# A change to a kernel

A Trainium2 kernel in raw Bass. Each change is traced through the code before it is run; then its result is given, and at the end why.

## The inputs

From the reference program:

~~~python
kernel_name = 'mk_macaron_d2_jaxref_r8_792da3'
~~~

The reference program's inputs, by name, type and shape:

~~~text
L0_attn_x: float32 [1, 2048, 128]
L0_attn_wq: float32 [128, 128]
L0_attn_wk: float32 [128, 128]
L0_attn_wv: float32 [128, 128]
L0_attn_wo: float32 [128, 128]
L0_attn_bo: float32 [128]
L0_ffn_Wr: float32 [8, 128]
L0_ffn_W1: float32 [8, 128, 512]
L0_ffn_b1: float32 [8, 512]
L0_ffn_Wo: float32 [512, 128]
L0_ffn_bo: float32 [128]
L0_ffn_gamma: float32 [128]
L0_ffn_beta: float32 [128]
L1_attn_W: float32 [384, 128]
L1_attn_b: float32 [384]
L1_ffn_W1: float32 [512, 128]
L1_ffn_b1: float32 [512]
L1_ffn_W2: float32 [128, 512]
L1_ffn_b2: float32 [128]
~~~

## The kernel

This version passes the check below. Parts that the changes do not touch are left out, as marked.

~~~python
from contextlib import ExitStack
import concourse.bass as bass
from concourse import mybir
F32 = mybir.dt.float32
BF16 = mybir.dt.bfloat16
F16 = mybir.dt.float16
I32 = mybir.dt.int32
ALU = mybir.AluOpType
ACT = mybir.ActivationFunctionType
AX = mybir.AxisListType
P = 128
T = 2048
# ... lines 13 to 16 left out
BPC = CH // P
# ... lines 18 to 25 left out
X_SCALE = 4096.0
NEG = -1.0e30
# ... lines 28 to 35 left out
class Chain:
    def __init__(self, semaphore):
        self.semaphore, self.count = semaphore, 0
    def on(self, engine):
        self.engine = engine
        return self
    def __call__(self, instruction):
        instruction.then_inc(self.semaphore, 1)
        self.count += 1
        return instruction
    def wait(self):
        if self.count:
            self.engine.wait_ge(self.semaphore, self.count)
def macaron_layers(nc, x_in, wq, wk, wv, wo, bo, wr, w1, b1, wo2, bo2, gamma, beta,
                   aw, ab, fw1, fb1, fw2, fb2, out):
    stack = ExitStack()
    names = [0]
    buffers = {}
    def sb(name, shape, dt=F32):
        if name not in buffers:
            buffers[name] = stack.enter_context(nc.sbuf_tensor(name, shape, dt))
        return buffers[name]
    def sem(name):
        names[0] += 1
        return stack.enter_context(nc.semaphore(f"{name}_{names[0]}"))
    with stack:
        blk = stack.enter_context(nc.Block())
        psum = stack.enter_context(nc.psum_tensor("psum", [P, 8, CH], F32))
        x_res = sb("x_res", [P, NB, D])
        ident = sb("ident", [P, P])
        ident_bf = sb("ident_bf", [P, P], BF16)
        causal_add = sb("causal_add", [P, CH])
        later_keys = sb("later_keys", [P, P], BF16)
        ones_mat = sb("ones_mat", [P, P])
        xn = sb("xn", [P, NB, D])
        xn_t = sb("xn_t", [P, T])
        hidden = sb("hidden", [P, 2, HT, CH])
        parts = sb("parts", [P, 8 * 2 * CH], F16)
        x_plus = sb("x_plus", [P, NB, D])
        q_slots = sb("q_slots", [P, NG, T], F16)
        k_slots = sb("k_slots", [P, NG, T], F16)
        exp_scale = sb("exp_scale", [P, 2])
        v_aug = sb("v_aug", [P, NB, H, DH + 1])
        w_qkv0 = sb("w_qkv0", [P, 3, D])
        w_qkv1 = sb("w_qkv1", [P, 3, D])
        wo_sb = sb("wo_sb", [P, D])
        bo_bc = sb("bo_bc", [P, D])
        bv_bc = sb("bv_bc", [P, D])
        bias_cols = sb("bias_cols", [P, 2 + HT])
        qk_bias, fb1_col = bias_cols[:, 0:2], bias_cols[:, 2:2 + HT]
        wr_t = sb("wr_t", [P, E])
        w1_parts = sb("w1_parts", [P, E, 2, HID], F16)
        w1_scale = sb("w1_scale", [P, 1])
        unscale = sb("unscale", [P, 1])
        b1_parts = sb("b1_parts", [NPART * E, HID], BF16)
        wo2_sb = sb("wo2_sb", [P, HT, D])
        bo2_bc = sb("bo2_bc", [P, D])
        gamma_half = sb("gamma_half", [P, D])
        beta_half = sb("beta_half", [P, D])
        rank = sb("rank", [P, E])
        tw1_t = sb("tw1_t", [P, HT, P], F16)
        tw2_t = sb("tw2_t", [P, HT, D])
        fb2_half = sb("fb2_half", [P, D])
        dve_chain = Chain(sem("dve_own"))
        slot_dram = [nc.dram_tensor(f"{n}_rows", [H, TERMS + 1, DH, T], F16, kind="Internal").ap() for n in ("q", "k")]
# ... lines 101 to 117 left out
        def norm_rstd(dve, own, s, eps, b0, n):
# ... lines 119 to 121 left out
            own(dve.tensor_scalar(t.bitcast(I32), v.bitcast(I32), 1, None, ALU.arith_shift_right))
            own.wait()
            own(dve.tensor_scalar(r.bitcast(I32), t.bitcast(I32), -1.0, float(0x5F3759DF), ALU.mult, ALU.add))
# ... lines 125 to 137 left out
        class Norms:
            def __init__(self, name, order):
                self.ready, self.order = sem(name), order
# ... lines 141 to 147 left out
        class Projection:
            V_BANK = 3
            def __init__(self, w_qkv, biased, norms, order):
                self.w_qkv, self.biased, self.norms, self.order = w_qkv, biased, norms, order
                self.xnt_psum, self.xnt_ready = sem("xnt_psum"), sem("xnt_ready")
                self.proj_done, self.hi_ready, self.lo_ready = sem("proj_done"), sem("hi_ready"), sem("lo_ready")
                self.v_psum, self.v_ready = sem("v_psum"), sem("v_ready")
# ... lines 155 to 218 left out
        def expert_layer(first, order, given, norms, next_norms, released=None, following=None):
# ... lines 220 to 231 left out
            xnt_psum, xhi_ready, xnt_ready = sem("xnt_psum"), sem("xhi_ready"), sem("xnt_ready")
            xlo_ready = sem("xlo_ready")
            logits_done, onehot_ready = sem("logits_done"), sem("onehot_ready")
            oht_psum, oht_ready = sem("oht_psum"), sem("oht_ready")
            mask_psum, mask_ready, xmask_ready = sem("mask_psum"), sem("mask_ready"), sem("xmask_ready")
            expert_mm, experts_done = sem("expert_mm"), sem("experts_done")
            gelu_done, down_done, y_ready = sem("gelu_done"), sem("down_done"), sem("y_ready")
            pool_pre = sem("pool_pre")
            if first:
                x_loaded = [sem(f"x_loaded{n}") for n in range(2)]
                w1_loaded = [sem(f"w1_loaded{n}") for n in range(2)]
                router_loaded, later_loaded = sem("router_loaded"), sem("later_loaded")
                N_LATER = 16
                masks_zeroed, masks_done, slots_set = sem("masks_zeroed"), sem("masks_done"), sem("slots_set")
                wmax_ready, wmax_turned, wmax_one, wmax_all = sem("wmax_ready"), sem("wmax_turned"), sem("wmax_one"), sem("wmax_all")
                wr_turned, wr_ready, w1_split = sem("wr_turned"), sem("wr_ready"), sem("w1_split")
                b1_split_ready, b1_moved = sem("b1_split_ready"), sem("b1_moved")
                sums_ready, total_ready, tern_ready, tern_turned, tern_copied = (
                    sem("sums_ready"), sem("total_ready"), sem("tern_ready"), sem("tern_turned"), sem("tern_copied"))
# ... lines 251 to 275 left out
                qk_max_ready, qk_max_turned, qk_diag_ready, qk_max_all = (
                    sem("qk_max_ready"), sem("qk_max_turned"), sem("qk_diag_ready"), sem("qk_max_all"))
                rest_rows_stored, qk_scaled = sem("rest_rows_stored"), sem("qk_scaled")
# ... lines 279 to 314 left out
            def _(pe):
# ... lines 316 to 330 left out
                def choices(n):
                    pe.wait_ge(onehot_ready, n + 1)
                    bank = psum[0:NPART * E, PREP_BANK, 0:CH // 2].bitcast(BF16)
                    for i in range(BPC):
                        last = pe.transpose(bank[:, i * P:(i + 1) * P],
                                            onehot[:, n * BPC + i, :, :].rearrange("p r e -> p (r e)"), ident_bf[:, :])
                    last.then_inc(oht_psum, 1)
                def masks_of(k):
# ... lines 339 to 342 left out
                    for i in range(BPC):
                        last = pe.matmul(psum[:, MASK_BANKS + k % 2, i * P:(i + 1) * P],
                                         onehot[:, n * BPC + i, 0, e:e + 1].broadcast_to([P, P]), ident_bf[:, :],
# ... lines 346 to 350 left out
                    if first and n == 0:
                        pe.wait_ge(w1_split, e + 1)
                    for t in range(HT):
                        if e == 0 and n >= 1:
                            pe.wait_ge(gelu_done, HT * (n - 1) + t + 1)
                        for wp, xp in ((0, 0), (0, 1), (1, 0)):
                            last = pe.matmul(psum[:, t, :], w1_parts[:, e, wp, t * P:(t + 1) * P],
                                             x_mask[:, k % NX, xp, :], start=(e == 0 and (wp, xp) == (0, 0)),
                                             stop=False)
                    last.then_inc(expert_mm, 1)
                def biases(n):
                    pe.wait_ge(oht_ready, n + 1)
                    if first and n == 0:
                        pe.wait_ge(b1_moved, 16 * NPART)
                    for t in range(HT):
                        pe.matmul(psum[:, t, :], b1_parts[:, t * P:(t + 1) * P], onehot_t[:, n % 2, :],
                                  start=False, stop=True).then_inc(experts_done, 1)
                def down(n):
                    pe.wait_ge(gelu_done, HT * (n + 1))
                    if n >= 1:
                        pe.wait_ge(y_ready, n)
                    if first and n == 0:
                        pe.wait_ge(later_loaded, 16 * N_LATER)
                    if first and n == 2:
                        pe.wait_ge(tern_copied, 1)
                    for i in range(BPC):
                        for t in range(HT):
                            last = pe.matmul(psum[:, DOWN_BANK, i * D:(i + 1) * D],
                                             hidden[:, n % 2, t, i * P:(i + 1) * P], wo2_sb[:, t, :],
                                             start=(t == 0), stop=(t == HT - 1))
                    last.then_inc(down_done, 1)
                def weights_max():
                    pe.wait_ge(masks_done, 6)
                    pe.wait_ge(router_loaded, 32)
                    pe.transpose(psum[:, 1, 0:E], wr_in, ident[0:E, 0:E]).then_inc(wr_turned, 1)
                    transposes(0)
                    pe.wait_ge(wmax_ready, 1)
                    pe.transpose(psum[0:1, 0, 0:P], wmax_col[:, :], ident[:, :]).then_inc(wmax_turned, 1)
                    logits(0)
                    pe.wait_ge(wmax_one, 1)
                    pe.matmul(psum[:, 0, P:P + 1], ones_mat[0:1, :], wmax_row[:, :], start=True,
                              stop=True).then_inc(wmax_all, 1)
                def other_weights_a():
                    pe.wait_ge(oht_ready, 3)
                    pe.wait_ge(sums_ready, 2)
                    pe.matmul(psum[:, PREP_BANK, 0:2], ones_mat[:, :], abs_sum[:, :], start=True, stop=True)
                    pe.transpose(psum[:, PREP_BANK, 2:4 + HT], col_in, ident[0:2 + HT, 0:2 + HT])
                    for t in range(3):
                        last = pe.transpose(psum[:, PREP_BANK, (t + 1) * P:(t + 2) * P], aw_in[:, t, :], ident[:, :])
                    last.then_inc(total_ready, 1)
                def qk_scales(part):
                    if part == 0:
                        pe.wait_ge(tern_copied, 1)
                        pe.wait_ge(qk_max_ready, 1)
                        pe.transpose(psum[0:3, PREP_BANK, 0:P], qk_max[:, :], ident[:, :]).then_inc(qk_max_turned, 1)
                    else:
                        pe.wait_ge(qk_diag_ready, 1)
                        pe.matmul(psum[:, PREP_BANK, P:P + 3], ones_mat[0:3, :], qk_max_diag[:, :], start=True,
                                  stop=True).then_inc(qk_max_all, 1)
                def other_weights_b():
                    pe.wait_ge(tern_ready, 2)
                    pe.wait_ge(y_ready, 2)
                    pe.wait_ge(oht_ready, NCH)
                    for bank, m in ((PREP_BANK, 0), (DOWN_BANK, 1)):
                        for t in range(HT):
# ... lines 416 to 458 left out
            def _(act):
                def transposed(n):
# ... lines 461 to 464 left out
                    act.activation(x_parts[:, n % 2, 0, :], psum[:, PREP_BANK, :], ACT.Copy,
                                   scale=X_SCALE).then_inc(xhi_ready, 1)
# ... lines 467 to 471 left out
                    act.copy(onehot_t[:, n % 2, :],
                             psum[0:NPART * E, PREP_BANK, 0:CH // 2].bitcast(BF16)).then_inc(oht_ready, 1)
                def gelus(n):
                    for t in range(HT):
                        act.wait_ge(experts_done, n * HT + t + 1)
                        if n >= 2:
                            act.wait_ge(down_done, n - 1)
                        act.activation(hidden[:, n % 2, t, :], psum[:, t, :], ACT.Gelu,
                                       scale=unscale[:, 0:1]).then_inc(gelu_done, 1)
                transposed(0)
                choices(0)
                for k in range(NCH * E):
                    act.wait_ge(mask_psum, k + 1)
                    if k >= NX:
                        act.wait_ge(xmask_ready, k - NX + 1)
                    act.copy(mask_sb[:, k % NX, :], psum[:, MASK_BANKS + k % 2, :]).then_inc(mask_ready, 1)
                    n, e = divmod(k, E)
                    if e == AHEAD_E and n + 1 < NCH:
                        transposed(n + 1)
                    if e == 3 + AHEAD_E and n + 1 < NCH:
                        choices(n + 1)
                    if e == AHEAD_E - 1 and n >= 1:
                        gelus(n - 1)
                if following:
                    following.high_parts(act, 0)
                gelus(NCH - 1)
            @blk.gpsimd
            def _(pool):
                if first:
                    pool.memset(ident[:, :], 0.0).then_inc(masks_zeroed, 1)
                    pool.memset(ident_bf[:, :], 0.0).then_inc(masks_zeroed, 1)
                    pool.memset(causal_add[:, :], 0.0).then_inc(masks_zeroed, 1)
                    pool.memset(later_keys[:, :], 0.0).then_inc(masks_zeroed, 1)
                    pool.memset(ones_mat[:, :], 1.0).then_inc(masks_done, 1)
                    pool.wait_ge(masks_zeroed, 4)
                    pool.affine_select(out=ident[:, :], in_=ident[:, :], compare_op=ALU.not_equal, fill=1.0,
                                       base=0, pattern=[[-1, P]], channel_multiplier=1).then_inc(masks_done, 1)
                    pool.affine_select(out=ident_bf[:, :], in_=ident_bf[:, :], compare_op=ALU.not_equal, fill=1.0,
                                       base=0, pattern=[[-1, P]], channel_multiplier=1).then_inc(masks_done, 1)
                    pool.affine_select(out=causal_add[:, CH - P:CH], in_=causal_add[:, CH - P:CH],
                                       compare_op=ALU.is_ge, fill=NEG, base=0, pattern=[[-1, P]],
                                       channel_multiplier=1).then_inc(masks_done, 1)
                    pool.affine_select(out=later_keys[:, :], in_=later_keys[:, :], compare_op=ALU.is_ge, fill=NEG,
                                       base=0, pattern=[[1, P]], channel_multiplier=-1).then_inc(masks_done, 1)
                    pool.iota(rank[:, :], pattern=[[-1, E]], base=E, channel_multiplier=0,
                              allow_small_or_imprecise_dtypes=True).then_inc(masks_done, 1)
                    pool.memset(k_slots[:, 1, :].bitcast(I32), 0).then_inc(slots_set, 1)
                    pool.memset(k_slots[0:H * MAX_PARTS, 0, :], MAX_UNIT).then_inc(slots_set, 1)
                    pool.wait_ge(later_loaded, 16 * N_LATER)
                    pool.wait_ge(sums_ready, 2)
                for n in range(NCH):
                    lo, hi = order[n] * BPC, (order[n] + 1) * BPC
                    norms.wait(pool, order[n])
                    pool.tensor_tensor(x_plus[:, lo:hi, :], xn[:, lo:hi, :], bcast_blocks(bo2_bc, BPC),
                                       ALU.add).then_inc(pool_pre, 1)
                    pool.tensor_tensor(x_res[:, lo:hi, :], x_res[:, lo:hi, :], bcast_blocks(beta_half, BPC),
                                       ALU.add).then_inc(pool_pre, 1)
            @blk.vector
            def _(dve):
                own = dve_chain.on(dve)
                def normalise(n):
                    norms.make(dve, own, s1, order[n])
                def rest_of_x(n):
                    dve.wait_ge(xhi_ready, n + 1)
                    dve.wait_ge(xnt_ready, n + 1)
                    dve.scalar_tensor_tensor(out=x_parts[:, n % 2, 1, :], in0=xn_t[:, n * CH:(n + 1) * CH], scalar=X_SCALE,
                                             in1=x_parts[:, n % 2, 0, :], op0=ALU.mult,
                                             op1=ALU.subtract).then_inc(xlo_ready, 1)
                def choose(n):
                    def per_block(ap):
                        return ap.rearrange("p (b a) -> p b a", a=1).broadcast_to([P, BPC, E])
                    dve.wait_ge(logits_done, n + 1)
                    own(dve.tensor_copy(logit[:, :, :], psum[:, PREP_BANK, 0:BPC * E].rearrange("p (b e) -> p b e", e=E)))
                    own.wait()
                    own(dve.tensor_reduce(top[:, :], logit[:, :, :], axis=AX.X, op=ALU.max))
                    own.wait()
                    own(dve.tensor_tensor(tied[:, :, :], logit[:, :, :], per_block(top[:, :]), ALU.is_ge))
                    own.wait()
                    if first and n == 0:
                        dve.wait_ge(masks_done, 6)
                    rank_b = rank[:, :].rearrange("p (a e) -> p a e", a=1).broadcast_to([P, BPC, E])
                    own(dve.tensor_tensor(tied[:, :, :], tied[:, :, :], rank_b, ALU.mult))
                    own.wait()
                    own(dve.tensor_reduce(top[:, :], tied[:, :, :], axis=AX.X, op=ALU.max))
                    own.wait()
                    for r in range(NPART):
                        last = own(dve.tensor_tensor(onehot[:, n * BPC:(n + 1) * BPC, r, :], tied[:, :, :],
                                                     per_block(top[:, :]), ALU.is_equal)) if r < NPART - 1 else \
                            dve.tensor_tensor(onehot[:, n * BPC:(n + 1) * BPC, r, :], tied[:, :, :],
                                              per_block(top[:, :]), ALU.is_equal)
                    last.then_inc(onehot_ready, 1)
                def finish(n):
                    lo, hi = order[n] * BPC, (order[n] + 1) * BPC
                    dve.wait_ge(down_done, n + 1)
                    dve.wait_ge(pool_pre, 2 * (n + 1))
                    dve.tensor_tensor(y[:, lo:hi, :], psum[:, DOWN_BANK, :].rearrange("p (b d) -> p b d", d=D),
                                      x_plus[:, lo:hi, :], ALU.add).then_inc(y_ready, 1)
                    dve.wait_ge(y_ready, n + 1)
                    norm_stats(dve, own, s2, y, lo, BPC)
                    norm_rstd(dve, own, s2, 1e-12, lo, BPC)
                    for b in range(lo, hi):
                        own(norm_apply(dve, s2, xn, y, b))
                    own.wait()
                    own(dve.tensor_tensor(y[:, lo:hi, :], xn[:, lo:hi, :], bcast_blocks(gamma_half, BPC), ALU.mult))
                    own.wait()
                    own(dve.tensor_tensor(x_res[:, lo:hi, :], y[:, lo:hi, :], x_res[:, lo:hi, :], ALU.add))
                def next_norm(n):
                    next_norms.make(dve, own, s1, order[n])
                def scale_of_w1():
                    own(dve.memset(wmax[:, :], 0.0))
                    own.wait()
                    for half in range(2):
                        dve.wait_ge(w1_loaded[half], 16)
# ... lines 585 to 599 left out
                    own(dve.tensor_scalar(exponent[:, :].bitcast(I32), wmax_col[:, :].bitcast(I32), 23, None,
                                          ALU.arith_shift_right))
                    own.wait()
                    own(dve.tensor_scalar(w1_scale[:, :].bitcast(I32), exponent[:, :].bitcast(I32),
                                          -float(2 ** 23), float((127 + 127 + 14) * 2 ** 23), ALU.mult, ALU.add))
                    own(dve.tensor_scalar(unscale[:, :].bitcast(I32), exponent[:, :].bitcast(I32),
# ... lines 606 to 655 left out
                def qk_scales(part):
# ... lines 657 to 671 left out
                    else:
# ... lines 673 to 679 left out
                        own(dve.tensor_scalar(qk_exponent[:, :].bitcast(I32), qk_scale[:, :].bitcast(I32), 23, None,
                                              ALU.arith_shift_right))
                        own.wait()
                        own(dve.tensor_scalar(qk_scale[:, :].bitcast(I32), qk_exponent[:, :].bitcast(I32),
                                              -float(2 ** 23), float((127 + 127 + 11) * 2 ** 23), ALU.mult, ALU.add))
                        own(dve.tensor_scalar(qk_unscale[:, :].bitcast(I32), qk_exponent[:, :].bitcast(I32),
                                              float(2 ** 23), float(-11 * 2 ** 23), ALU.mult, ALU.add))
                        own.wait()
                        own(dve.scalar_tensor_tensor(out=exp_scale[:, :], in0=qk_unscale[:, :], scalar=SCALE,
                                                     in1=qk_unscale[:, :], op0=ALU.mult, op1=ALU.mult))
                        for layer, w in ((0, w_qkv0), (1, w_qkv1)):
                            own(dve.tensor_scalar(w[:, 0:2, :], w[:, 0:2, :], qk_scale[:, layer:layer + 1], None,
# ... lines 692 to 741 left out
        def ternary_layer(last_layer, order, given, norms, next_norms, released, following=None):
            s1 = NormScratch("norm")
            xnt_psum, hi_ready, lo_ready = sem("xnt_psum"), sem("hi_ready"), sem("lo_ready")
            x_parts = parts[:, 0:4 * CH].rearrange("p (n r t) -> p n r t", n=2, r=2)
            up_done, relu_done, down_done = sem("up_done"), sem("relu_done"), sem("down_done")
            pool_pre, x_ready, stored = sem("pool_pre"), sem("x_ready"), sem("stored")
# ... lines 748 to 788 left out
            def _(act):
                def features(n):
# ... lines 791 to 793 left out
                    act.activation(x_parts[:, n % 2, 0, :], psum[:, 4 + n % 2, :], ACT.Copy,
                                   scale=X_SCALE).then_inc(hi_ready, 1)
                features(0)
                for n in range(NCH):
                    for t in range(HT):
# ... lines 799 to 801 left out
                        act.activation(hidden[:, n % 2, t, :], psum[:, t, :], ACT.Relu,
                                       bias=fb1_col[:, t:t + 1], scale=1.0 / X_SCALE).then_inc(relu_done, 1)
# ... lines 804 to 868 left out
        def units_beside_quads():
            deadlines, quad_cost, unit_cost = [], [0], [0]
            for n, s in enumerate(STEPS):
# ... lines 872 to 888 left out
        TURNS = [t for s in STEPS[:AHEAD] for t in ((None, max_units_of(s)), (None, []))]
        units_left = [u for s in STEPS[AHEAD:] for u in max_units_of(s)]
        for q, count in zip([q for s in STEPS for q in quads_of(s)], units_beside_quads()):
            TURNS.append((q, units_left[:count]))
            units_left = units_left[count:]
        assert not units_left
        TURNS += [(None, [])] * 5
        def attention_layer(proj, layer, projected, given, next_norms, next_given, released):
            s1 = NormScratch("norm")
            ctx = xn
            NP = 4
            probs = hidden[:, :, :, :].rearrange("p a (b c) q -> p (a b) c q", c=2)
            out_t = xn_t[:, 0:2 * CH].rearrange("p (a q) -> p a q", a=2)
            ctx_t = parts[:, :].bitcast(F32)
            recip = sb("recip", [P, 2, BPC, G])
            junk = sb("junk", [P, 2, CH], BF16)
            part_max = sb("part_max", [P, 2, G, BPC, NCH])
            neg_max = sb("neg_max", [P, 2, G * BPC])
            nm_parts = sb("nm_parts", [G * BPC, 2, MAX_PARTS, P], F16)
            parts_stored = [sem(f"parts_stored{i}") for i in range(2)]
            q_landed = [sem(f"q_landed{n}") for n in range(NCH)]
            k_landed = [sem(f"k_landed{n}") for n in range(1, NCH)]
            def load_rows(engine, slots, m, n):
                cols = slice(n * CH, (n + 1) * CH)
                return engine.dma_start(slots[:, :, cols],
                                        slot_dram[m].rearrange("(g h) i d t -> (h i d) g t", h=G)[:, :, cols])
            def rows_of(h):
                return slice(SLOT * h, SLOT * (h + 1))
            ring_read, ring_full, o_bank_set = sem("ring_read"), sem("ring_full"), sem("o_bank_set")
            negmax_ready = sem("negmax_ready")
            negmax_landed = [sem(f"negmax_landed{i}") for i in range(4)]
            scores_done, exp_done, pv_done = sem("scores_done"), sem("exp_done"), sem("pv_done")
            out_copied = sem("out_copied")
            S_BANKS, O_BANK, RING_BANKS, RING = 0, 4, 5, 3
            LATE_NORM, LAST_PROJECTION = 1, 3
            step_no = {s: i for i, s in enumerate(STEPS)}
            quad_no = {q: i for i, q in enumerate(q for q, _ in TURNS if q)}
            diagonal = {q for q in quad_no if q[1] >= BPC * q[0][1]}
            def first_query(q):
                (_, c), j = q
                return max(0, j - BPC * c) * P
            def late_work():
                plan, ended_m, ended_q = [], [], []
                for q, units in TURNS:
                    m_now = [u[0] for u in units if u == max_units_of(u[0])[-1]]
                    q_now = [q[0]] if q and q[1] == BPC * (q[0][1] + 1) - 1 else []
                    plan.append((m_now, ended_m[-1] if ended_m else [], ended_q[-1] if ended_q else [],
                                 ended_q[-2] if len(ended_q) > 1 else []))
                    ended_m.append(m_now)
                    ended_q.append(q_now)
                return plan
            PLAN = late_work()
            idle = max(turn for turn, (_, turn_max, _, _) in enumerate(PLAN) if turn_max)
            tail, norm_turn = {}, {}
            for turn, (_, _, _, turn_out) in enumerate(PLAN):
                for g, c in turn_out:
                    if g == NG - 1:
                        if projected:
                            tail.setdefault(turn + 1, []).append(("turned", c))
                            tail.setdefault(turn + 2, []).append(("project", c))
                        if c in next_norms.order[:next_given]:
                            norm_turn[idle + 1 + 3 * (NCH - 1 - c)] = c
            RING_ITEMS, ring_no = [], {}
            for (_, units), (_, turn_max, _, turn_out) in zip(TURNS, PLAN):
                RING_ITEMS.append([("scores", u) for u in units] + [("max", s) for s in turn_max] +
                                  [("out", s) for s in turn_out])
                RING_ITEMS[-1] += tail.get(len(RING_ITEMS) - 1, [])
                for item in RING_ITEMS[-1]:
                    ring_no[item] = len(ring_no)
            last_unit = {s: max(n for item, n in ring_no.items() if item[0] == "scores" and item[1][0] == s)
                         for s in STEPS}
            @blk.tensor
            def _(pe):
                def score_tile(q, pr):
                    (g, c), j = q
                    n = quad_no[q]
                    off = first_query(q)
                    if j == 0 and pr == 0:
                        pe.wait_ge(negmax_landed[step_no[q[0]] % 4], 16 * MAX_PARTS * (step_no[q[0]] // 4 + 1))
                    tile = 2 * n + pr
                    if tile >= 2:
                        pe.wait_ge(exp_done, tile - 1)
                    for par in range(2):
                        rows = rows_of(2 * pr + par)
                        last = pe.matmul(psum[:, S_BANKS + 2 * (tile % 2) + par, off:CH],
                                         k_slots[rows, g, j * P:(j + 1) * P],
                                         q_slots[rows, g, c * CH + off:(c + 1) * CH],
                                         start=True, stop=q not in diagonal)
                    if q in diagonal:
                        for par in range(2):
                            last = pe.matmul(psum[:, S_BANKS + 2 * (tile % 2) + par, off:off + P],
                                             ident_bf[:, :], later_keys[:, :], start=False, stop=True)
                    last.then_inc(scores_done, 1)
                def values(q):
                    (g, c), j = q
                    n = quad_no[q]
                    off = first_query(q)
                    pe.wait_ge(exp_done, 2 * n + 2)
                    if j == 0:
                        pe.wait_ge(*((out_copied, step_no[q[0]]) if step_no[q[0]] else (o_bank_set, 1)))
                    for h in range(G):
                        last = pe.matmul(psum[VW * h:VW * h + DH + 1, O_BANK, off:CH],
                                         v_aug[:, j, G * g + h, :],
                                         probs[:, (2 * n + h // 2) % NP, h % 2, off:CH],
                                         start=(j == 0), stop=(j == BPC * (c + 1) - 1))
                    last.then_inc(pv_done, 1)
                def ring_item(item):
                    kind, what = item
                    n = ring_no[item]
                    bank = RING_BANKS + n % RING
                    if n >= RING:
                        pe.wait_ge(ring_read, n - RING + 1)
                    if kind == "scores":
                        (g, c), i, kc, h = what
                        if (g, i, kc, h) == (0, 0, 0, 0):
                            pe.wait_ge(q_landed[c], 16 if c else 16 * 2)
                            if c:
                                pe.wait_ge(k_landed[c - 1], 16)
                        w = CH if kc < c else (i + 1) * P
                        qb = BPC * c + i
                        last = pe.matmul(psum[:, bank, 0:w], q_slots[rows_of(h), g, qb * P:(qb + 1) * P],
                                         k_slots[rows_of(h), g, kc * CH:kc * CH + w], start=True, stop=True)
                    elif kind == "max":
                        k = step_no[what]
                        pe.wait_ge(negmax_ready, k + 1)
                        last = pe.transpose(psum[0:G * BPC, bank, 0:P], neg_max[:, k % 2, :], ident[:, :])
                    elif kind == "turned":
                        pe.wait_ge(ring_read, ring_no["out", (NG - 1, what)] + 1)
                        for i in range(BPC):
                            last = pe.transpose(psum[:, bank, i * P:(i + 1) * P], ctx[:, what * BPC + i, :], ident[:, :])
# ... lines 1019 to 1024 left out
                    else:
                        k = step_no[what]
                        pe.wait_ge(out_copied, k + 1)
# ... lines 1028 to 1030 left out
                    last.then_inc(ring_full, 1)
                for n in range(NCH - 1):
                    if n >= 1:
                        proj.queries_keys(pe, n)
                    if n + 1 < NCH - 1:
                        proj.transposes(pe, n + 1)
                    proj.values(pe, n)
                pe.wait_ge(*released)
                previous = None
                for turn, ((q, _), items) in enumerate(zip(TURNS, RING_ITEMS)):
                    if turn == LAST_PROJECTION:
                        proj.transposes(pe, NCH - 1)
                        proj.queries_keys(pe, NCH - 1)
                        proj.values(pe, NCH - 1)
                    if turn == LAST_PROJECTION + 1:
                        pe.wait_ge(proj.lo_ready, 2 * NCH)
                        pe.wait_ge(proj.v_ready, NCH)
                    cuts = [0, len(items) // 4, len(items) // 2 + len(items) // 4, len(items)]
                    if q:
                        score_tile(q, 0)
                    for item in items[cuts[0]:cuts[1]]:
                        ring_item(item)
                    if q:
                        score_tile(q, 1)
                    for item in items[cuts[1]:cuts[2]]:
                        ring_item(item)
                    if previous:
                        values(previous)
                    for item in items[cuts[2]:cuts[3]]:
                        ring_item(item)
                    previous = q
            @blk.scalar
            def _(act):
                for n in range(1, NCH):
                    proj.high_parts(act, n)
                for (q, _), (_, _, copy_out, _) in zip(TURNS, PLAN):
                    if q:
                        n = quad_no[q]
                        off = first_query(q)
                        for pr in range(2):
                            tile = 2 * n + pr
                            act.wait_ge(scores_done, tile + 1)
                            if tile >= NP:
                                act.wait_ge(pv_done, (tile - NP) // 2 + 1)
                            bank = S_BANKS + 2 * (tile % 2)
                            act.activation(probs[:, tile % NP, :, off:CH], psum[:, bank:bank + 2, off:CH],
                                           ACT.Exp, scale=exp_scale[:, layer:layer + 1]).then_inc(exp_done, 1)
                    for s in copy_out:
                        k = step_no[s]
                        last_quad = quad_no[(s, BPC * (s[1] + 1) - 1)]
                        act.wait_ge(pv_done, last_quad + 1)
                        if k >= 2:
                            act.wait_ge(ring_full, ring_no["out", STEPS[k - 2]] + 1)
                        act.copy(out_t[:, k % 2, :], psum[:, O_BANK, :]).then_inc(out_copied, 1)
            @blk.vector
            def _(dve):
                own = dve_chain.on(dve)
                dve.memset(psum[:, O_BANK, :], 0.0).then_inc(o_bank_set, 1)
                for n in range(NCH - 1):
                    if n >= 1:
                        proj.low_parts(dve, n)
                    proj.values_out(dve, n)
                junk_used = [0, 0]
                for turn, (items, (m_now, _, _, _)) in enumerate(zip(RING_ITEMS, PLAN)):
                    if turn == LATE_NORM:
                        for chunk in proj.norms.order[given:]:
                            proj.norms.make(dve, own, s1, chunk)
                    if turn == LAST_PROJECTION:
                        proj.low_parts(dve, NCH - 1)
                        proj.values_out(dve, NCH - 1)
                        dve.wait_ge(proj.xnt_psum, NCH)
                    for item in items:
                        kind, what = item
                        n = ring_no[item]
                        bank = RING_BANKS + n % RING
                        dve.wait_ge(ring_full, n + 1)
                        if kind == "scores":
                            s, i, kc, h = what
                            dst = part_max[:, step_no[s] % 2, h, i, kc:kc + 1]
# ... lines 1110 to 1112 left out
                            else:
# ... lines 1114 to 1116 left out
                                dve.tensor_tensor_reduce(out=junk[:, n % 2, 0:w], in0=psum[:, bank, 0:w],
                                                         in1=causal_add[:, CH - w:CH], scale=1.0,
# ... lines 1119 to 1137 left out
                            dve.scalar_tensor_tensor(out=nm_parts[:, k % 2, 1, :], in0=src, scalar=1.0 / MAX_UNIT,
                                                     in1=nm_parts[:, k % 2, 0, :], op0=ALU.mult,
                                                     op1=ALU.subtract).then_inc(ring_read, 1)
                            dve.wait_ge(ring_read, n + 1)
                        else:
                            (g, c), k = what, step_no[what]
                            rows = psum[:, bank, :].rearrange("p (b h w) -> p b h w", h=G, w=VW)
                            own(dve.reciprocal(recip[:, k % 2, :, :], rows[:, :, :, DH]))
                            own.wait()
                            r = recip[:, k % 2, :, :].rearrange("p b (h a) -> p b h a", a=1)
                            dst = ctx[:, c * BPC:(c + 1) * BPC, g * G * DH:(g + 1) * G * DH]
                            dve.tensor_tensor(dst.rearrange("p b (h d) -> p b h d", d=DH), rows[:, :, :, 0:DH],
                                              r.broadcast_to([P, BPC, G, DH]), ALU.mult).then_inc(ring_read, 1)
                            dve.wait_ge(ring_read, n + 1)
                            if g == NG - 1 and not projected:
                                rows = slice(c * BPC, (c + 1) * BPC)
                                own(dve.tensor_tensor(x_res[:, rows, :], ctx[:, rows, :], x_res[:, rows, :], ALU.add))
                    if turn in norm_turn:
                        next_norms.make(dve, own, s1, norm_turn[turn])
                    for s in m_now:
                        k = step_no[s]
                        dve.wait_ge(ring_read, last_unit[s] + 1)
                        if k >= 2:
                            dve.wait_ge(ring_full, ring_no["max", STEPS[k - 2]] + 1)
                        dve.tensor_reduce(neg_max[:, k % 2, :],
                                          part_max[:, k % 2, :, :, 0:s[1] + 1].rearrange("p h i c -> p (h i) c"),
                                          axis=AX.X, op=ALU.max, negate=True).then_inc(negmax_ready, 1)
            @blk.gpsimd
            def _(pool):
                for n in range(1, NCH):
                    pool.wait_ge(parts_stored[n % 2], 16 * 2 * TERMS * (n // 2 + 1))
                    load_rows(pool, k_slots, 1, proj.order[n]).then_inc(k_landed[proj.order[n] - 1], 16)
            @blk.sync
            def _(sp):
                def slots_of(n):
                    c = proj.order[n]
                    cols = slice(c * CH, (c + 1) * CH)
                    if n >= 2:
                        sp.wait_ge(parts_stored[n % 2], 16 * 2 * TERMS * (n // 2))
                    for m in range(2):
                        sp.wait_ge(proj.lo_ready, 2 * n + m + 1)
                        for i, r in enumerate((Q_PARTS, K_PARTS)[m]):
                            sp.dma_start(slot_dram[m][:, i, :, cols],
                                         proj.parts_of(n, m)[:, r, :]).then_inc(parts_stored[n % 2], 16)
                    sp.wait_ge(parts_stored[n % 2], 16 * 2 * TERMS * (n // 2 + 1))
                    load_rows(sp, q_slots, 0, c).then_inc(q_landed[c], 16)
                    if n == 0:
                        load_rows(sp, k_slots, 1, c).then_inc(q_landed[c], 16)
                for n in range(NCH - 1):
                    slots_of(n)
                for k, (g, c) in enumerate(STEPS):
                    if k == AHEAD:
                        slots_of(NCH - 1)
                    sp.wait_ge(ring_read, ring_no["max", STEPS[k]] + 1)
                    for r in range(MAX_PARTS):
                        sp.dma_start(q_slots[MAX_ROW + r::SLOT, g, c * CH:(c + 1) * CH],
                                     nm_parts[:, k % 2, r, :]).then_inc(negmax_landed[k % 4], 16)
                for i in range(4):
                    sp.wait_ge(negmax_landed[i], 16 * MAX_PARTS * len(STEPS[i::4]))
            return ring_read, len(ring_no)
        UP, DOWN = (0, 1, 2, 3), (3, 2, 1, 0)
        BETWEEN, TURNING = (3, 2, 0, 1), (0, 3, 1, 2)
        orders = (UP, UP, BETWEEN, TURNING, TURNING, DOWN)
        norms = [Norms(f"xn_ready{i}", order) for i, order in enumerate((UP, UP, BETWEEN, BETWEEN, TURNING, DOWN))]
# ... lines 1202 to 1227 left out
~~~

## The check

Each version is built for the chip and then run in the instruction-level simulator with its race detector on. The run must end, and the outputs must be finite and agree with the reference within bounds. A version can fail by a data race, a semaphore race, a deadlock, NaN or inf, wrong values, a read of memory that it has not written, or a refusal by the build. The simulator fills memory that was never written with NaN and refuses most reads of bytes that still belong to an earlier tile.

## Change 1, to the kernel above

~~~diff
--- before.py
+++ after.py
@@ -65,7 +65,6 @@
         ident = sb("ident", [P, P])
         ident_bf = sb("ident_bf", [P, P], BF16)
         causal_add = sb("causal_add", [P, CH])
-        later_keys = sb("later_keys", [P, P], BF16)
         ones_mat = sb("ones_mat", [P, P])
         xn = sb("xn", [P, NB, D])
         xn_t = sb("xn_t", [P, T])
@@ -380,7 +379,7 @@
                                              start=(t == 0), stop=(t == HT - 1))
                     last.then_inc(down_done, 1)
                 def weights_max():
-                    pe.wait_ge(masks_done, 6)
+                    pe.wait_ge(masks_done, 5)
                     pe.wait_ge(router_loaded, 32)
                     pe.transpose(psum[:, 1, 0:E], wr_in, ident[0:E, 0:E]).then_inc(wr_turned, 1)
                     transposes(0)
@@ -501,9 +500,8 @@
                     pool.memset(ident[:, :], 0.0).then_inc(masks_zeroed, 1)
                     pool.memset(ident_bf[:, :], 0.0).then_inc(masks_zeroed, 1)
                     pool.memset(causal_add[:, :], 0.0).then_inc(masks_zeroed, 1)
-                    pool.memset(later_keys[:, :], 0.0).then_inc(masks_zeroed, 1)
                     pool.memset(ones_mat[:, :], 1.0).then_inc(masks_done, 1)
-                    pool.wait_ge(masks_zeroed, 4)
+                    pool.wait_ge(masks_zeroed, 3)
                     pool.affine_select(out=ident[:, :], in_=ident[:, :], compare_op=ALU.not_equal, fill=1.0,
                                        base=0, pattern=[[-1, P]], channel_multiplier=1).then_inc(masks_done, 1)
                     pool.affine_select(out=ident_bf[:, :], in_=ident_bf[:, :], compare_op=ALU.not_equal, fill=1.0,
@@ -511,8 +509,6 @@
                     pool.affine_select(out=causal_add[:, CH - P:CH], in_=causal_add[:, CH - P:CH],
                                        compare_op=ALU.is_ge, fill=NEG, base=0, pattern=[[-1, P]],
                                        channel_multiplier=1).then_inc(masks_done, 1)
-                    pool.affine_select(out=later_keys[:, :], in_=later_keys[:, :], compare_op=ALU.is_ge, fill=NEG,
-                                       base=0, pattern=[[1, P]], channel_multiplier=-1).then_inc(masks_done, 1)
                     pool.iota(rank[:, :], pattern=[[-1, E]], base=E, channel_multiplier=0,
                               allow_small_or_imprecise_dtypes=True).then_inc(masks_done, 1)
                     pool.memset(k_slots[:, 1, :].bitcast(I32), 0).then_inc(slots_set, 1)
@@ -548,7 +544,7 @@
                     own(dve.tensor_tensor(tied[:, :, :], logit[:, :, :], per_block(top[:, :]), ALU.is_ge))
                     own.wait()
                     if first and n == 0:
-                        dve.wait_ge(masks_done, 6)
+                        dve.wait_ge(masks_done, 5)
                     rank_b = rank[:, :].rearrange("p (a e) -> p a e", a=1).broadcast_to([P, BPC, E])
                     own(dve.tensor_tensor(tied[:, :, :], tied[:, :, :], rank_b, ALU.mult))
                     own.wait()
@@ -918,12 +914,12 @@
             negmax_ready = sem("negmax_ready")
             negmax_landed = [sem(f"negmax_landed{i}") for i in range(4)]
             scores_done, exp_done, pv_done = sem("scores_done"), sem("exp_done"), sem("pv_done")
-            out_copied = sem("out_copied")
+            out_copied, later_zeroed = sem("out_copied"), sem("later_zeroed")
             S_BANKS, O_BANK, RING_BANKS, RING = 0, 4, 5, 3
             LATE_NORM, LAST_PROJECTION = 1, 3
             step_no = {s: i for i, s in enumerate(STEPS)}
             quad_no = {q: i for i, q in enumerate(q for q, _ in TURNS if q)}
-            diagonal = {q for q in quad_no if q[1] >= BPC * q[0][1]}
+            diagonal_no = {q: i for i, q in enumerate(q for q in quad_no if q[1] >= BPC * q[0][1])}
             def first_query(q):
                 (_, c), j = q
                 return max(0, j - BPC * c) * P
@@ -973,17 +969,15 @@
                         last = pe.matmul(psum[:, S_BANKS + 2 * (tile % 2) + par, off:CH],
                                          k_slots[rows, g, j * P:(j + 1) * P],
                                          q_slots[rows, g, c * CH + off:(c + 1) * CH],
-                                         start=True, stop=q not in diagonal)
-                    if q in diagonal:
-                        for par in range(2):
-                            last = pe.matmul(psum[:, S_BANKS + 2 * (tile % 2) + par, off:off + P],
-                                             ident_bf[:, :], later_keys[:, :], start=False, stop=True)
+                                         start=True, stop=True)
                     last.then_inc(scores_done, 1)
                 def values(q):
                     (g, c), j = q
                     n = quad_no[q]
                     off = first_query(q)
                     pe.wait_ge(exp_done, 2 * n + 2)
+                    if q in diagonal_no:
+                        pe.wait_ge(later_zeroed, 2 * (diagonal_no[q] + 1))
                     if j == 0:
                         pe.wait_ge(*((out_copied, step_no[q[0]]) if step_no[q[0]] else (o_bank_set, 1)))
                     for h in range(G):
@@ -1167,6 +1161,13 @@
                 for n in range(1, NCH):
                     pool.wait_ge(parts_stored[n % 2], 16 * 2 * TERMS * (n // 2 + 1))
                     load_rows(pool, k_slots, 1, proj.order[n]).then_inc(k_landed[proj.order[n] - 1], 16)
+                for q in diagonal_no:
+                    off = first_query(q)
+                    for tile in (2 * quad_no[q], 2 * quad_no[q] + 1):
+                        pool.wait_ge(exp_done, tile + 1)
+                        mine = probs[:, tile % NP, :, off:off + P]
+                        pool.affine_select(out=mine, in_=mine, compare_op=ALU.is_ge, fill=0.0, base=0,
+                                           pattern=[[0, 2], [1, P]], channel_multiplier=-1).then_inc(later_zeroed, 1)
             @blk.sync
             def _(sp):
                 def slots_of(n):
~~~

### Trace

1. The diff by hunk.
- Hunk 1 drops the SBUF tensor `later_keys`.
- Hunks 2 and 5 lower the PE and DVE waits on `masks_done` from 6 to 5.
- Hunk 3 drops the `later_keys` memset; `masks_zeroed` goes from 4 to 3.
- Hunk 4 drops the `later_keys` `affine_select` and its `masks_done` increment.
- Hunk 6 adds the semaphore `later_zeroed` and replaces `diagonal` with the numbering `diagonal_no`.
- Hunk 7 removes the mask matmuls into the score banks, makes every score matmul `stop=True`, and adds a `later_zeroed` wait in `values`.
- Hunk 8 adds Pool `affine_select`s in place on `probs`, waiting on `exp_done` and incrementing `later_zeroed`.

2. Mask counts. `masks_zeroed` now has three increments (`ident`, `ident_bf`, `causal_add`), matching the wait of 3. `masks_done` has `ones_mat`, `ident`, `ident_bf`, `causal_add` and the `iota` on `rank`, five in all. Both printed waits ask for the full five, so only all five meet them. `later_keys` appears in no other printed line. Lines left out could hold another wait on `masks_done`; they are not printed.

3. Removed block. It held no wait. `last.then_inc(scores_done, 1)` now sits on the `par` = 1 score matmul. Matmuls complete in program order on TensorE (the Trainium skill, TensorE: Matmul & The Clock Gate), so that increment covers both banks. Each score matmul is a complete group in its own bank.

4. Operands of the new instruction. `probs` is a view of `hidden`, fp32 in SBUF, which GpSimd may access. `mine` has shape [P, 2, P] and the pattern has counts 2 and P, which agree. The condition is column minus partition at or above 0. The partition is the key inside block j and the column is the query from `off`, so keys at or before the query are kept. The removed mask used the same pattern `[[1, P]]`, multiplier -1 and `is_ge`. The bytes are written by the Exp into `probs[:, tile % NP, :, off:CH]`, which contains `off:off + P`, and Pool waits `exp_done` >= tile + 1 before reading them.

5. Counts by hand. `UP = (0, 1, 2, 3)` gives NCH = 4, so CH = 512 and BPC = 4. Take a step with c = 0 as the first, so quads 0 to 3 are all diagonal. The order of `STEPS` is left out.
- Quad 0 has tiles 0 and 1 in slots 0 and 1, `off` = 0. Pool waits for `exp_done` 1 and 2, `later_zeroed` reaches 2, and `values` waits for 2.
- Quad 1 has tiles 2 and 3 in slots 2 and 3, `off` = 128, and `values` waits for 4.
- Quad 2 has tiles 4 and 5, back in slots 0 and 1. ACT waits `pv_done` >= (4 - 4)//2 + 1 = 1, so `values` of quad 0 is complete, and that followed `later_zeroed` >= 2. The Pool writes to slots 0 and 1 are ordered before the rewrite.
- A following step with c = 1 has j = 0 to 3 off the diagonal and j = 4 to 7 numbered 4 to 7, with waits 10, 12, 14 and 16. The last diagonal quad waits for the full total.

6. Can other increments meet the wait 2(d + 1)? The next pair, for quad n + 1, can be issued early, since `score_tile` of quad n + 1 precedes `values(previous)`. The GpSimd queue is strict FIFO per core (the Trainium skill, TensorE: Matmul & The Clock Gate) and an instruction completes once all eight cores finish (the Trainium skill, GPSIMD Engine Reference). So a later select cannot complete ahead of an earlier one. Neighbouring selects touch different slots, and each core handles only its own partitions, so the warning about cores running ahead does not apply.

7. Is there a cycle through Pool's order? Pool first runs three `load_rows`, and the last waits on `parts_stored` from `slots_of(3)`. That needs `proj.lo_ready` for chunk 3, produced at turn `LAST_PROJECTION` = 3, and SP's wait on the "max" items of the first `AHEAD` steps. The first 2·AHEAD turns hold no quad, and a "max" item comes one turn after its units end. If the last such item falls in the first quad's turn, its `ring_item` still precedes the first `values`, which comes one turn later. `AHEAD` is left out. With AHEAD >= 2 the first quad is at turn 4 or later, and turn 4 already waits `proj.lo_ready` >= 2·NCH. The printed lines show no cycle.

8. Values: the Exp now sees unmasked scores. Before, `later_keys` added NEG = -1e30 in PSUM for keys after the query, so the Exp gave 0 there. Now `act.activation(probs..., psum..., ACT.Exp, scale=exp_scale...)` reads the raw scores of those keys.

9. What is subtracted from them? The row maximum enters through `q_slots[MAX_ROW + r::SLOT, ...]` against the `MAX_UNIT` rows of `k_slots`. It comes from `part_max`, where the `tensor_tensor_reduce` adds `causal_add[:, CH - w:CH]` with w = (i + 1)·P for the diagonal chunk. The maximum therefore covers only allowed keys. A later key's score minus that maximum has no upper bound of 0.

10. Does the excess reach overflow? fp32 exp overflows above about 88.7. Query 0 has one allowed key and 127 later keys in its block, so the argument is positive whenever any later key scores higher than that one. The input scale is not printed. The kernel splits q and k into fp16 parts over `TERMS` products, scales them by measured maxima, and runs a separate pass for the exact maximum. That effort fits scores large enough that exp is unsafe without the true maximum. With such scores the gap exceeds 88.7 on some head and `probs` holds inf. An in-range result instead requires small scores.

11. Is the inf removed? The select replaces exactly those elements with 0.0 before `values` reads them (steps 4 and 5), and columns from `off + P` on have no later keys in block j. The final outputs would be right. The inf is still written by the Exp and read by the select as `in_`, and the check counts NaN or inf on the way as a failure.

12. Weighing. The counts, the slot reuse and the Pool order close on `later_zeroed`, `pv_done` and `exp_done`. The one fault followed through is the exp of unmasked later-key scores against a causal-only maximum. It does not depend on the schedule, only on the score range, which the printed lines suggest is large but do not state. If scores are small, the version passes, with the Pool write to `probs` as the riskiest access, closed by `pe.wait_ge(later_zeroed, 2 * (diagonal_no[q] + 1))`. The forecast is inf in `probs` at an early diagonal quad.

Verdict before the run: it produces NaN or inf (chance of passing: 42 in 100).

### Result

The version produced NaN or inf.

~~~text
NonfiniteError: dt.float32@psum_set:[[4096, 128], [1, 1024]]_acted has 150 nonfinite elements, 0.11444091796875%
~~~

## Trying a fix

Steps 8 to 10 found it. The pattern [[4096, 128], [1, 1024]] is two full PSUM banks, hence `off` = 0, read by the Exp; 150 of 131072 results are nonfinite, the stated 0.1144 per cent. Exp arguments need a bound before evaluation; ACT can supply it alone.

~~~diff
--- before.py
+++ after.py
@@ -96,5 +96,7 @@
         tw2_t = sb("tw2_t", [P, HT, D])
         fb2_half = sb("fb2_half", [P, D])
+        neg_exp_scale = sb("neg_exp_scale", [P, 2])
         dve_chain = Chain(sem("dve_own"))
+        act_chain = Chain(sem("act_own"))
         slot_dram = [nc.dram_tensor(f"{n}_rows", [H, TERMS + 1, DH, T], F16, kind="Internal").ap() for n in ("q", "k")]
         x_dram = x_in[0].rearrange("(b p) d -> p b d", p=P)
@@ -682,4 +684,6 @@
                                               float(2 ** 23), float(-11 * 2 ** 23), ALU.mult, ALU.add))
                         own.wait()
+                        own(dve.scalar_tensor_tensor(out=neg_exp_scale[:, :], in0=qk_unscale[:, :], scalar=-SCALE,
+                                                     in1=qk_unscale[:, :], op0=ALU.mult, op1=ALU.mult))
                         own(dve.scalar_tensor_tensor(out=exp_scale[:, :], in0=qk_unscale[:, :], scalar=SCALE,
                                                      in1=qk_unscale[:, :], op0=ALU.mult, op1=ALU.mult))
@@ -1068,6 +1072,12 @@
                                 act.wait_ge(pv_done, (tile - NP) // 2 + 1)
                             bank = S_BANKS + 2 * (tile % 2)
-                            act.activation(probs[:, tile % NP, :, off:CH], psum[:, bank:bank + 2, off:CH],
-                                           ACT.Exp, scale=exp_scale[:, layer:layer + 1]).then_inc(exp_done, 1)
+                            weights = probs[:, tile % NP, :, off:CH]
+                            src, factor = psum[:, bank:bank + 2, off:CH], exp_scale[:, layer:layer + 1]
+                            if q in diagonal_no:
+                                own = act_chain.on(act)
+                                own(act.activation(weights, src, ACT.Relu, scale=-1.0))
+                                own.wait()
+                                src, factor = weights, neg_exp_scale[:, layer:layer + 1]
+                            act.activation(weights, src, ACT.Exp, scale=factor).then_inc(exp_done, 1)
                     for s in copy_out:
                         k = step_no[s]
~~~

On diagonal quads Relu of the negated score, then Exp with the negated scale, evaluates exp(min(score, 0) * scale), at most 1. Allowed scores lie at or below zero up to rounding, and Pool still zeroes later keys. The chain wait orders the in-place read. One semaphore and 8 bytes per partition are added, below the 256 freed. Risks are the left-out ordering of the scale write, the semaphore total, or a Pool fault hidden so far; a pass is likely. Chance of passing: 80 in 100.

The patched version passed the check.

The pass confirms finite results and, in the simulator, the orders through `later_zeroed` and the added chain; the patched version was not run on a chip. It cures the fault and keeps Pool's select. It gives up a single pass per diagonal tile: Relu, a wait, then Exp, over `off:CH` although only `off:off + P` holds later keys. "ACT can supply it alone" is not exact: DVE writes `neg_exp_scale`.

## Why change 1 failed

The subtracted maximum is taken with `causal_add`, so it bounds allowed keys only, and an Exp that also sees later keys has no upper bound on its argument. The rule comes from the code and the message. The same Exp stands in the passing kernel, protected by the `ident_bf` by `later_keys` matmul.

On a chip the overflowed elements lie where the select writes 0.0 before `values` passes its `later_zeroed` wait, so by the code only the checker likely objects; how the select treats an inf input was not run.

The trace in hindsight. Steps 8 to 11 decided it, with the inf counted before the select clears it. Step 10 rested on a guess about the score range, as the input scale is not printed; the nonfinite elements settle that the excess passes 88.7. Steps 5 and 7 rested on the left-out `STEPS` and `AHEAD`, and step 2 on no further `masks_done` wait in left-out lines. The failing run stopped at the Exp. The patched version keeps those counts, waits and the Pool order and ran to the end with right outputs, so in the simulator the ordering of steps 6 and 7 holds, and the select masks as step 11 expects, there on finite values.

To carry over. When a causal mask moves from before the exp to after it, check whether the subtracted maximum also covers the masked keys. If it covers only allowed keys, the exp can overflow, and the simulator rejects the inf at the activation even though a later instruction overwrites it. Clamping the argument before the exp lets the later mask stay.
